# A change to a kernel

A Trainium2 kernel in Tile for eight cores. Each change is traced through the code before it is run; then its result is given, and at the end why.

## The inputs

From the reference program:

~~~python
kernel_name = 'mk_audio_tower_d1_tok_aud1d1024_r4_bf751c'
~~~

The reference program's inputs, by name, type and shape, before any split over the cores:

~~~text
x: bfloat16 [8, 120000]
L0_tok_W: bfloat16 [256, 80]
L0_tok_b: bfloat16 [256]
L0_tok_ln_gamma: bfloat16 [256]
L0_tok_ln_beta: bfloat16 [256]
L0_attn_Wq: bfloat16 [256, 256]
L0_attn_bq: bfloat16 [256]
L0_attn_Wk: bfloat16 [256, 256]
L0_attn_bk: bfloat16 [256]
L0_attn_Wv: bfloat16 [256, 256]
L0_attn_bv: bfloat16 [256]
L0_attn_Wo: bfloat16 [256, 256]
L0_attn_bo: bfloat16 [256]
L0_ffn_clip_x: bfloat16 [1]
L0_ffn_clip_down: bfloat16 [1]
L0_ffn_w_gate: bfloat16 [704, 256]
L0_ffn_w_up: bfloat16 [704, 256]
L0_ffn_w_down: bfloat16 [256, 704]
~~~

## The kernel

This version passes the check below. Parts that the changes do not touch are left out, as marked.

~~~python
import numpy as np
import ml_dtypes
import concourse.bass as bass
import concourse.tile as tile
from concourse import mybir
from concourse.libnrt import PhysicalAddress, get_dma_mask_from_physical, logical_to_physical_core_id
from concourse.kernels.custom_comms.mesh import tile_mesh_allgather_device
BF = mybir.dt.bfloat16
F32 = mybir.dt.float32
I8 = mybir.dt.int8
AF = mybir.ActivationFunctionType
ALU = mybir.AluOpType
AX = mybir.AxisListType
PSUM = bass.MemoryType.PSUM
ET_ = mybir.EngineType
OFFS = [1024, 512, 256, 128, 64, 32, 16, 8, 4, 2, 1, 0]
NT = 1500
NP = 1536
PAD = 64
GROUPS = [list(range(8))]
CH = [(0, 512), (512, 512), (1024, 476)]
LNEXP = "natural_log_exp_and_others"
RSQ = "abs_reciprocal_sqrt_and_small"
def input_shard_spec():
    return {"x": (("core_a", "core_b", "hbm"), None)}
def _consts():
    ident = np.eye(128, dtype=np.float32)
    cen = (np.eye(256) - 1.0 / 256).astype(np.float32).reshape(2, 128, 256).transpose(1, 0, 2).reshape(128, 512)
    e = np.zeros((128, 3, 32), np.float32)
    for tt in range(3):
        for p in range(128):
            e[p, tt, 8 * tt + p // 16] = 1
    ones = np.full((128, 128), 1.0 / 256, np.float32)
    st4 = np.tile(np.eye(32, dtype=np.float32), (4, 1))
    return np.concatenate([ident, cen, e.reshape(128, 96), ones, st4, ident * (NT - 12)], 1)
def kernel(tc, ins, outs):
    nc = tc.nc
    out = outs[0]
    mm = nc.tensor.matmul
# ... lines 40 to 43 left out
    vd = nc.dram_tensor("vd", [32 + NP, 256], BF)
    with tc.tile_pool(name="const", bufs=1) as cp, tc.tile_pool(name="act", bufs=1) as ap, tc.tile_pool(name="small", bufs=1) as sp:
        vp_cm = tc.tile_pool(name="v4p", bufs=1)
        vpool = vp_cm.__enter__()
        psA = tc.tile_pool(name="psA", bufs=1, space=PSUM)
        wkA = tc.tile_pool(name="wkA", bufs=2)
        pp = psA.__enter__()
        wk = wkA.__enter__()
        wsrc = cp.tile([128, 512], BF, name="wsrc")
        nc.vector.memset(wsrc[:], 0.0)
        nc.scalar.preload_act_table_set(RSQ)
        cst = cp.tile([128, cst_np.shape[1] - 128], BF, name="cst")
        idt = cp.tile([128, 128], BF, name="idt")
        xr = wk.tile([125, 12, 80], BF, name="xr", bufs=1)
# ... lines 58 to 61 left out
        E = cst[:, 512:608].rearrange("p (a b) -> p a b", a=3)
        ones = cst[:, 608:736]
        st4 = cst[:, 736:768]
        identz = cst[:, 768:896]
        waug = wk.tile([128, 2, 97], BF, name="waug", bufs=1)
# ... lines 67 to 70 left out
        vecs = cp.tile([128, 6, 2], BF, name="vecs")
        wr3 = wk.tile([128, 3, 2, 256], BF, name="wr3", bufs=1)
# ... lines 73 to 76 left out
        wro = cp.tile([128, 2, 256], BF, name="wro")
        nc.sync.dma_start(out=wro[:], in_=ins["L0_attn_Wo"][:, :].rearrange("(a p) f -> p a f", p=128))
        bvn = sp.tile([128, 2], BF, name="bvn")
        nc.sync.dma_start(out=bvn[:], in_=ins["L0_attn_bv"][:].rearrange("(a p) -> p a", p=128))
        wgu = cp.tile([128, 11, 256], BF, name="wgu")
# ... lines 82 to 84 left out
        wd = cp.tile([128, 2, 704], BF, name="wd")
        nc.sync.dma_start(out=wd[:], in_=ins["L0_ffn_w_down"][:, :].rearrange("(a p) f -> p a f", p=128))
        idf = cp.tile([128, 128], F32, name="idf")
        nc.sync.dma_start(out=idf[:], in_=idf_d[:, :])
        clips = cp.tile([128, 2], BF, name="clips")
        nc.sync.dma_start(out=clips[:, 0:1], in_=ins["L0_ffn_clip_x"][:].partition_broadcast(128))
        nc.sync.dma_start(out=clips[:, 1:2], in_=ins["L0_ffn_clip_down"][:].partition_broadcast(128))
        eps = cp.tile([128, 1], F32, name="eps")
        nc.vector.memset(eps[:], 1e-5)
        vec = cp.tile([128, 6, 2], F32, name="vec")
        gamma, beta, bk, bq, bo = [vec[:, i, :] for i in range(1, 6)]
        hT = ap.tile([128, 2, NT], BF, name="hT")
        aT = ap.tile([128, 2, NP], BF, name="aT")
        wT = {n: (cp if n == "o" else wk).tile([128, 2, 256], BF, name="wT_" + n, bufs=1) for n in "qkvo"}
        cwoT = cp.tile([128, 2, 256], BF, name="cwoT")
        wguT = cp.tile([128, 2, 11 * 128], BF, name="wguT")
        wdT = cp.tile([128, 6, 256], BF, name="wdT")
        sigf = sp.tile([128, 2], F32, name="sigf")
        sigt = sp.tile([128, 2], F32, name="sigt")
        def warm(o, k):
            for _ in range(k):
                mm(o, wsrc[:, 0:128], wsrc[:, 0 : o.shape[-1]], start=True, stop=True)
        def ln_chunks(pp, wk, src_fn, out_fn, wa=(0, 0, 0), wb=(0, 0, 0), acts=()):
            st = {}
            def A(t3):
                n = CH[t3][1]
                hc = [pp.tile([128, 512], F32, tag="hc", bufs=6, name=f"hc{c}") for c in range(2)]
                warm(hc[0][:], wa[t3])
                for c in range(2):
                    src_fn(t3, c, hc[c][:, 0:n])
                st[t3] = [hc]
            def B(t3):
                n = CH[t3][1]
                hc = list(st[t3][0])
                sq = wk.tile([128, 2, 512], BF, tag="sq", bufs=3, name="sq")
# ... lines 120 to 122 left out
                else:
                    hcb = wk.tile([128, 512], BF, tag="hcb", bufs=3, name="hcb")
# ... lines 125 to 128 left out
            def C(t3):
                n = CH[t3][1]
                sq = st[t3][2]
                vp = pp.tile([128, 512], F32, tag="aux", bufs=2, name="vp")
                warm(vp[:], wb[t3])
                for c in range(2):
                    mm(vp[:, 0:n], ones, sq[:, c, 0:n], start=(c == 0), stop=(c == 1))
                st[t3].append(vp)
            def R(t3):
                n = CH[t3][1]
                rs = wk.tile([128, 512], BF, tag="rs", bufs=3, name="rs")
                act(rs[:, 0:n], st[t3][3][:, 0:n], AF.Abs_reciprocal_sqrt, bias=eps[:])
                st[t3].append(rs)
            def O(t3):
                out_fn(t3, st[t3][1], st[t3][4])
            return A, B, C, R, O
        aux = lambda name="aux": pp.tile([128, 512], F32, tag="aux", bufs=2, name=name)
        xT = wk.tile([128, NT], BF, name="xT", bufs=1)
        nc.gpsimd.memset(xT[64:128, :], 0.0)
        nc.gpsimd.memset(xT[96:97, :], 1.0)
        xn = wk.tile([128, 2, NT], BF, name="xn", bufs=1)
        hn = wk.tile([128, 2, NT], BF, tag="hn", bufs=1, name="hn")
        def ln1_src(t3, c, o):
            s0, n = CH[t3]
            mm(o, wc[:, 128 * c : 128 * c + 128], xT[0:97, s0 : s0 + n], start=True, stop=True)
        def ln1_out(t3, hc, rs):
            s0, n = CH[t3]
            ss = slice(s0, s0 + n)
            for c in range(2):
                nc.vector.tensor_tensor(hn[:, c, ss], hc[c][:, 0:n], rs[:, 0:n], ALU.mult)
            for c in range(2):
                nc.vector.tensor_scalar(hn[:, c, ss], hn[:, c, ss], gamma[:, c : c + 1], beta[:, c : c + 1], ALU.mult, ALU.add)
        def ln2_out(t3, hc, rs):
            s0, n = CH[t3]
            nc.vector.tensor_tensor(xn[:, :, s0 : s0 + n], hT[:, :, s0 : s0 + n], rs[:, None, 0:n].to_broadcast((128, 2, n)), ALU.mult)
        def cen_src(t3, c, o):
            s0, n = CH[t3]
            for kk in range(2):
                mm(o, cen[:, kk, 128 * c : 128 * c + 128], hT[:, kk, s0 : s0 + n], start=(kk == 0), stop=(kk == 1))
        def gelu(t3):
            s0, n = CH[t3]
            act(hT[:, :, s0 : s0 + n], hn[:, :, s0 : s0 + n], AF.Gelu)
        wrop = cp.tile([128, 2, 256], BF, name="wrop")
        won = cp.tile([128, 2, 256], BF, name="won")
        bo2 = sp.tile([128, 2], F32, name="bo2")
        wneg = wk.tile([128, 3, 2], BF, tag="wneg", bufs=1, name="wneg")
        wab = cp.tile([128, 11], F32, name="wab")
        sgu = cp.tile([128, 11], F32, name="sgu")
        winv = cp.tile([128, 11], F32, name="winv")
        wdb = cp.tile([128, 2], F32, name="wdb")
        sd = cp.tile([128, 2], F32, name="sd")
        dinv = cp.tile([128, 2], F32, name="dinv")
        wfl = wr3[:].rearrange("p i a f -> p (i a) f")
        wfold = wk.tile([128, 6, 128], F32, name="wfold", bufs=1)
        wneg6 = wneg[:].rearrange("p i a -> p (i a)")
        def wsums():
            nc.gpsimd.tensor_tensor(wfold[:], wfl[:, :, 0:128], wfl[:, :, 128:256], ALU.add)
            w = 64
            while w:
                nc.gpsimd.tensor_tensor(wfold[:, :, 0:w], wfold[:, :, 0:w], wfold[:, :, w : 2 * w], ALU.add)
                w //= 2
            nc.gpsimd.tensor_scalar(wneg6, wfold[:, :, 0], -1.0 / 256, None, ALU.mult)
# ... lines 191 to 195 left out
        def wtrans_mm(i):
            pt = aux("ptw").rearrange("p (b f) -> p b f", b=2)
            for b in range(2):
                for a in range(2):
                    o = pt[:, b, 128 * a : 128 * a + 128]
                    mm(o, wr3[:, i, a, 128 * b : 128 * b + 128], ident, start=True, stop=False)
                    mm(o, wneg[:, i, a : a + 1].to_broadcast((128, 128)), ident, start=False, stop=True)
            ptws[i] = pt
        def wtrans_ev(i):
            pt, w = ptws[i], wT["kqv"[i]]
            if i == 2:
                for b in range(2):
                    nc.vector.tensor_copy(w[:, b, :].rearrange("p (c d h) -> p c h d", c=2, d=16), pt[:, b].rearrange("p (c h d) -> p c h d", c=2, h=8))
            else:
                nc.vector.tensor_copy(w[:], pt)
        def wabs(a, b):
            nc.vector.tensor_reduce(wab[:, a:b], wgu[:, a:b, :], AX.X, ALU.max, apply_absolute_value=True)
        def weights2(aux):
            pt = aux("ptw").rearrange("p (b f) -> p b f", b=2)
            for b in range(2):
                for a in range(2):
                    mm(pt[:, b, 128 * a : 128 * a + 128], wrop[:, a, 128 * b : 128 * b + 128], ident, start=True, stop=True)
            act(wT["o"][:], pt, AF.Copy)
            pt = aux("ptw").rearrange("p (b f) -> p b f", b=2)
            for b in range(2):
                for a in range(2):
                    mm(pt[:, b, :], wrop[:, a, 128 * b : 128 * b + 128], cen[:, a, :], start=(a == 0), stop=(a == 1))
            act(cwoT[:], pt, AF.Copy)
            ptn = aux("ptn")
            for b in range(2):
                for a in range(2):
                    mm(ptn[:, 256 * b + 128 * a : 256 * b + 128 * a + 128], wro[:, a, 128 * b : 128 * b + 128], ident, start=True, stop=True)
            act(won[:].rearrange("p a b -> p (a b)"), ptn[:], AF.Copy)
            pbv = aux("pbv")
            for c in range(2):
                for b in range(2):
                    mm(pbv[:, c : c + 1], won[:, b, 128 * c : 128 * c + 128], bvn[:, b : b + 1], start=(b == 0), stop=(b == 1))
            for c in range(2):
                act(bo2[:, c : c + 1], pbv[:, c : c + 1], AF.Identity, bias=bo[:, c : c + 1])
        A1, B1, C1, R1, O1 = ln_chunks(pp, wk, ln1_src, ln1_out, acts=(2,))
        A2, B2, C2, R2, O2 = ln_chunks(pp, wk, cen_src, ln2_out, wa=(3, 0, 0))
        with tc.manual_schedule(engines={ET_.Activation, ET_.PE, ET_.DVE}):
# ... lines 238 to 240 left out
            for g in range(3):
                pt = pp.tile([80, 4, 128], BF, tag="hc", bufs=6, name="pt")
                for j in range(4):
                    nc.tensor.transpose(pt[:, j, 0:125], xr[:, 4 * g + j, :], ident[0:125, 0:125])
                if g == 1:
                    act(xTv[:, 4 * g : 4 * g + 4, :], pt[:, :, 0:125], AF.Copy)
                else:
                    nc.vector.tensor_copy(xTv[:, 4 * g : 4 * g + 4, :], pt[:, :, 0:125])
            for kk in range(2):
                mm(wcp[0:97, 0:256], waug[:, kk, :], cen[:, kk, :], start=(kk == 0), stop=(kk == 1))
            wc = wk.tile([97, 256], BF, name="wc", bufs=1)
            act(wc[:], wcp[0:97, 0:256], AF.Copy)
            for t3 in range(3):
                A1(t3)
# ... lines 255 to 258 left out
            for t3 in range(3):
                C1(t3)
                R1(t3)
            wps = aux("wps")
            warm(wps[:], 12)
            wtrans_mm(0)
            wtrans_mm(1)
# ... lines 266 to 284 left out
            O2(0)
            wabs(0, 2)
            O2(1)
            O2(2)
            nc.scalar.preload_act_table_set(LNEXP)
        qT = vpool.tile([128, 2, NT], BF, name="qT")
        kT = vpool.tile([128, 2, PAD + NT], BF, name="kT")
        nc.gpsimd.memset(kT[:, :, 0:PAD], 0.0)
        vtok = vpool.tile([128, 12, 256], BF, name="vtok")
        nc.gpsimd.memset(vtok[64:128, 11, :], 0.0)
        zrow = sp.tile([32, 256], BF, name="zrow")
        nc.gpsimd.memset(zrow[:], 0.0)
        nc.sync.dma_start(out=vd[0:32, :], in_=zrow[:])
        pr0 = ap.tile([128, 4, NP], BF, name="pr0")
        for i in range(4):
            nc.gpsimd.memset(pr0[:, i, 0 : OFFS[i]], 0.0)
        def kq(c):
            for t3, (s0, w) in enumerate(CH):
                p = [pp.tile([128, 512], F32, tag="hc", bufs=6, name="pqk") for _ in range(2)]
                for i, n in enumerate("kq"):
                    for kk in range(2):
                        mm(p[i][:, 0:w], wT[n][:, kk, 128 * c : 128 * c + 128], xn[:, kk, s0 : s0 + w], start=(kk == 0), stop=(kk == 1))
                if c == 0:
                    nc.vector.tensor_scalar(kT[:, c, PAD + s0 : PAD + s0 + w], p[0][:, 0:w], bk[:, c : c + 1], None, ALU.add)
                else:
                    act(kT[:, c, PAD + s0 : PAD + s0 + w], p[0][:, 0:w], AF.Identity, bias=bk[:, c : c + 1])
                act(qT[:, c, s0 : s0 + w], p[1][:, 0:w], AF.Identity, bias=bq[:, c : c + 1])
        with tc.manual_schedule(engines={ET_.Activation, ET_.PE, ET_.DVE}):
            kq(0)
            for g in range(3):
                for h in range(2):
                    p = pp.tile([128, 2, 256], F32, tag="hc", bufs=6, name="pv")
# ... lines 317 to 320 left out
                            mm(p[0:n, j, :], xn[:, kk, 128 * t : 128 * t + n], wT["v"][:, kk, :], start=(kk == 0), stop=(kk == 1))
                    t = 4 * g + 2 * h
                    if t < 10:
                        act(vtok[:, t : t + 2, :], p[:], AF.Copy)
                    else:
                        act(vtok[:, 10, :], p[:, 0, :], AF.Copy)
                        act(vtok[0:92, 11, :], p[0:92, 1, :], AF.Copy)
                nc.sync.dma_start(out=vd[32 + 512 * g : 32 + 512 * g + 512, :].rearrange("(t p) f -> p t f", p=128), in_=vtok[:, 4 * g : 4 * g + 4, :])
            kq(1)
            wabs(2, 4)
        wkA.__exit__(None, None, None)
        psA.__exit__(None, None, None)
        psB = tc.tile_pool(name="psB", bufs=1, space=PSUM, side="left")
        pp = psB.__enter__()
        banks = {}
        def open_banks(c, name):
            if c in banks:
                banks[c].__exit__(None, None, None)
            cm = tc.tile_pool(name=name, bufs=1, space=PSUM, side=("left", "right")[c])
            banks[c] = cm
            return cm.__enter__()
        with tc.tile_pool(name="att", bufs=1) as at:
            aux = lambda shape=(128, 512), dt=F32, name="aux": pp.tile(list(shape), dt, tag="aux", bufs=2, name=name)
            POOL_QK = ((4, 8), (4, 8, 9, 10))
            v4 = [None] + [at.tile([128, 48, 256], BF, name=f"v4_{og}") for og in (1, 2)]
# ... lines 346 to 348 left out
                    nb = off // 32
                    if nb:
                        nc.gpsimd.memset(v4[og][32 * o : 32 * o + 32, 0:nb, :], 0.0)
                    r0 = 32 + 32 * nb - off
                    nc.sync.dma_start(out=v4[og][32 * o : 32 * o + 32, nb:48, :], in_=vd[r0 : r0 + 32 * (48 - nb), :].rearrange("(b i) f -> i b f", i=32))
            scs, prs, S, accs, puk = {}, {}, {0: {}, 1: {}}, {}, {}
            atoks = [[at.tile([128, 4, 128], BF, name=f"atok{c}{b}") for b in range(3)] for c in range(2)]
            g4s = [at.tile([128, 2, 4, 96], BF, name=f"g4_{c}") for c in range(2)]
            gts = [at.tile([128, 5, 96], BF, name=f"gt_{c}") for c in range(2)]
            vtB = at.tile([128, 256], BF, name="vtB")
            def prod(c, oi):
                og, i = oi // 4, oi % 4
                if (c, og) not in prs:
                    prs[c, og] = pr0 if og == 0 else vpool.tile([128, 4, NP], BF, tag="pr", bufs=3, name="pr")
                o = OFFS[oi]
                lo = o if o >= 128 else 0
                eng = nc.gpsimd if oi in POOL_QK[c] else nc.vector
                eng.tensor_tensor(prs[c, og][:, i, lo:NT], qT[:, c, lo:NT], kT[:, c, PAD + lo - o : PAD + NT - o], ALU.mult)
            def score(c, og):
                if c not in scs:
                    scs[c] = open_banks(c, f"sc{c}").tile([128, 3, 512], F32, name="sc")
                sc, pr = scs[c], prs[c, og]
                for tt in range(3):
                    for j in range(4):
                        t = 3 * j + tt
                        n = 128 if t < 11 else 92
                        mm(sc[32 * j : 32 * j + 32, og, :].rearrange("p (o n) -> p o n", o=4)[:, :, 0:n], E[:, tt, :], pr[:, :, 128 * t : 128 * t + n], start=(tt == 0), stop=(tt == 2), skip_group_check=True)
            def sm_max(c):
                sc = scs[c]
                mx = at.tile([128, 128], F32, tag="mx", bufs=2, name="mx")
                nc.vector.tensor_reduce(mx[:], sc[:].rearrange("p g (o t) -> p t (g o)", o=4), AX.X, ALU.max)
                mneg = at.tile([128, 128], BF, tag="mneg", bufs=2, name="mneg")
                nc.vector.tensor_scalar(mneg[:], mx[:], 0.0, -1.0, ALU.max, ALU.mult)
                ee = at.tile([128, 13, 128], BF, tag="ee", bufs=2, name="ee")
                act(ee[:, 12, :], mneg[:], AF.Exp, scale=0.25)
                for og in range(3):
                    mm(sc[:, og, :], ident, mneg[:, None, :].to_broadcast((128, 4, 128)), start=False, stop=True, skip_group_check=True)
                for og in range(3):
                    act(ee[:, 4 * og : 4 * og + 4, :].rearrange("p a b -> p (a b)"), sc[:, og, :], AF.Exp, scale=0.25)
                zp = aux(name="zp")
                mm(zp[:, 0:128], identz, ee[:, 12, :], start=True, stop=False)
                for o in range(12):
                    mm(zp[:, 0:128], ident, ee[:, o, :], start=False, stop=(o == 11))
                lz = at.tile([128, 128], F32, tag="lz", bufs=2, name="lz")
                act(lz[:], zp[:, 0:128], AF.Ln)
                rz = at.tile([128, 128], BF, tag="rz", bufs=2, name="rz")
                S[c]["rz_act"] = act(rz[:], lz[:], AF.Exp, scale=-1.0)
                S[c].update(ee=ee, rz=rz)
            def sm_diff(c):
                ee = S[c]["ee"]
                dd = at.tile([128, 12, 128], BF, tag="dd", bufs=1, name="dd")
                nc.vector.tensor_tensor(dd[:], ee[:, 0:12, :], ee[:, 12:13, :].to_broadcast((128, 12, 128)), ALU.subtract)
                S[c]["dd"] = dd
            def sm_norm(c):
                ee, rz, dd = S[c]["ee"], S[c]["rz"], S[c]["dd"]
                g = at.tile([128, 12, 128], BF, tag="g", bufs=2, name="g")
                g0 = at.tile([128, 128], BF, tag="g0", bufs=2, name="g0")
                nc.vector.tensor_tensor(g[:, 0:4, :], dd[:, 0:4, :], rz[:, None, :].to_broadcast((128, 4, 128)), ALU.mult)
                nc.vector.tensor_tensor(g0[:], ee[:, 12, :], rz[:], ALU.mult)
                for og in (2, 1):
                    nc.vector.tensor_tensor(
                        g[:, 4 * og : 4 * og + 4, :].rearrange("p a b -> p (a b)").rearrange("p (s o i) -> p o s i", s=4, o=4),
                        dd[:, 4 * og : 4 * og + 4, :].rearrange("p o (s i) -> p o s i", s=4),
                        rz[:].rearrange("p (s i) -> p s i", s=4)[:, None].to_broadcast((128, 4, 4, 32)),
                        ALU.mult,
                    )
                gf = g[:].rearrange("p a b -> p (a b)")
                pgs = aux((128, 5, 4, 32), BF, "pg0")
                for i in range(5):
                    nc.tensor.transpose(pgs[:, i].rearrange("p j x -> p (j x)"), g0[:] if i == 4 else g[:, i, :], ident)
                act(gts[c][:].rearrange("p o (j x) -> p o j x", j=4), pgs[:, :, :, 0:24], AF.Copy)
                for og in (2, 1):
                    pgs = aux((128, 4, 4, 32), BF, "pgs")
                    for s in range(4):
                        nc.tensor.transpose(pgs[:, s].rearrange("p j x -> p (j x)"), gf[:, 512 * og + 128 * s : 512 * og + 128 * s + 128], ident)
                    S[c]["g4_act"] = act(g4s[c][:, og - 1].rearrange("p s (j x) -> p s j x", j=4), pgs[:, :, :, 0:24], AF.Copy)
            def gb(ap_):
                nt = ap_.shape[-1] // 8
                return ap_.rearrange("p (t h) -> p t h", h=8)[:, :, None, :].to_broadcast((128, nt, 16, 8))
            def uniform(c):
                un = at.tile([128, 12, 16, 8], BF, tag="un", bufs=1, name="un")
                nc.gpsimd.tensor_tensor(un[:], vtB[:, 128 * c : 128 * c + 128].rearrange("p (d h) -> p d h", d=16)[:, None].to_broadcast((128, 12, 16, 8)), gb(gts[c][:, 4, :]), ALU.mult)
                S[c]["un"] = un[:].rearrange("p t d h -> p (t d h)")
            def uniform_acc(c):
                for b in range(3):
                    mm(accs[c][b][:], ident, S[c]["un"][:, 512 * b : 512 * b + 512], start=False, stop=False, skip_group_check=True)
            def pv_far(c, oi):
                m = OFFS[oi] // 128
                first = c not in accs
                if first:
                    b_ = open_banks(c, f"acc{c}")
                    accs[c] = [b_.tile([128, 512], F32, name=f"acc{b}") for b in range(3)]
                u = at.tile([128, 12, 16, 8], BF, tag="uf", bufs=3, name="uf")
                nc.vector.tensor_tensor(u[:, m:12], vtok[:, 0 : 12 - m, 128 * c : 128 * c + 128].rearrange("p t (d h) -> p t d h", d=16), gb(gts[c][:, oi, 8 * m : 96]), ALU.mult)
                uf = u[:].rearrange("p t d h -> p (t d h)")
                for b in range(3):
                    lo = max(128 * m, 512 * b)
                    if lo < 512 * b + 512:
                        mm(accs[c][b][:, lo - 512 * b : 512], ident, uf[:, lo : 512 * b + 512], start=first, stop=False, skip_group_check=True)
            def pv_mul(c, og, s, eng, b=None):
                if (c, og) not in puk:
                    puk[c, og] = vpool.tile([128, 4, NP], BF, tag="pr", bufs=3, name="pus")
                t = slice(0, 12) if b is None else slice(4 * b, 4 * b + 4)
                eng.tensor_tensor(
                    puk[c, og][:, s, :].rearrange("p (t d h) -> p t d h", t=12, d=16)[:, t],
                    v4[og][:].rearrange("p (t s) (c d h) -> p s c t d h", s=4, c=2, d=16)[:, s, c, t],
                    gb(g4s[c][:, og - 1, s, :])[:, t],
                    ALU.mult,
                )
            def pv_acc(c, *ogs, bs=(0, 1, 2)):
                for b in bs:
                    for og, s in ogs:
                        mm(accs[c][b][32 * s : 32 * s + 32, :], st4, puk[c, og][:, s, 512 * b : 512 * b + 512], start=False, stop=(og == 1), skip_group_check=True)
            def pv_evac(c, b, eng):
                o = atoks[c][b][:].rearrange("p t x -> p (t x)")
                if eng is None:
                    act(o, accs[c][b][:], AF.Copy)
                else:
                    eng.tensor_copy(o, accs[c][b][:])
            def pv_tr(c, b, eng):
                pt = aux((128, 4, 128), BF, "pta")
                for t in range(4):
                    nc.tensor.transpose(pt[:, t, :], atoks[c][b][:, t, :], ident)
                o = aT[:, c, 512 * b : 512 * b + 512]
                if eng is None:
                    act(o, pt[:].rearrange("p t x -> p (t x)"), AF.Copy)
                else:
                    eng.tensor_copy(o, pt[:].rearrange("p t x -> p (t x)"))
            hcs, L = {}, []
            def ln3_h(t3, c):
                s0, n = CH[t3]
                k = 2 * t3 + c
                if k // 3 == len(L):
                    b_ = open_banks(k // 3, f"L{k // 3}")
                    L.append([b_.tile([128, 512], F32, name=f"L{b}") for b in range(3)])
                o = L[k // 3][k % 3]
                hcs[t3, c] = o
                for kk in range(2):
                    mm(o[:, 0:n], cen[:, kk, 128 * c : 128 * c + 128], hT[:, kk, s0 : s0 + n], start=(kk == 0), stop=False)
            def ln3_a(t3, c):
                s0, n = CH[t3]
                o = hcs[t3, c]
                mm(o[:, 0:n], cwoT[:, 0, 128 * c : 128 * c + 128], aT[:, 0, s0 : s0 + n], start=False, stop=False)
            def ln3_pre(t3, c):
                ln3_h(t3, c)
                ln3_a(t3, c)
            def ln3_last(t3, c):
                s0, n = CH[t3]
                mm(hcs[t3, c][:, 0:n], cwoT[:, 1, 128 * c : 128 * c + 128], aT[:, 1, s0 : s0 + n], start=False, stop=True)
            wq8 = at.tile([128, 11, 256], I8, name="wq8")
            wd8 = sp.tile([128, 2, 704], I8, name="wd8")
            def f_h(c, t3):
                s0, n = CH[t3]
                act(hT[:, c, s0 : s0 + n], hT[:, c, s0 : s0 + n], AF.Identity, bias=bo2[:, c : c + 1])
            def f_q8(a):
                act(wq8[:, a, :], wgu[:, a, :], AF.Copy, scale=winv[:, a : a + 1])
            def f_qb(a, b):
                nc.gpsimd.tensor_copy(wgu[:, a:b, :], wq8[:, a:b, :])
            def f_d(a):
                nc.gpsimd.tensor_scalar(wd8[:, a, :], wd[:, a, :], dinv[:, a : a + 1], None, ALU.mult)
                nc.gpsimd.tensor_scalar(wd[:, a, :], wd8[:, a, :], sd[:, a : a + 1], None, ALU.mult)
            V, P = nc.vector, nc.gpsimd
            with tc.manual_schedule(engines={ET_.DVE, ET_.Pool}):
                for og in (1, 0, 2):
                    for i in range(4):
                        prod(0, 4 * og + i)
                    score(0, og)
                prod(1, 4)
                weights2(lambda name: aux(name=name))
                for t3 in range(3):
                    for c in range(2):
                        f_h(c, t3)
                wabs(4, 8)
                prod(1, 5)
                sm_max(0)
                prod(1, 6)
                vtp = aux(name="vtp")
                for t in range(12):
                    n = 128 if t < 11 else 92
                    mm(vtp[:, 0:256], ones[0:n, :], vtok[0:n, t, :], start=(t == 0), stop=(t == 11))
                act(vtB[:], vtp[:, 0:256], AF.Copy, scale=256.0)
                prod(1, 7)
                score(1, 1)
                for i in range(4):
                    prod(1, i)
                score(1, 0)
                prod(1, 8)
                prod(1, 9)
                prod(1, 10)
                wabs(8, 11)
                nc.vector.tensor_scalar(sgu[:], wab[:], 1.0 / 127, None, ALU.mult)
                nc.vector.reciprocal(winv[:], sgu[:])
                for a in range(2):
                    nc.vector.tensor_reduce(wdb[:, a : a + 1], wd[:, a], AX.X, ALU.max, apply_absolute_value=True)
                sm_diff(0)
                nc.vector.tensor_scalar(sd[:], wdb[:], 1.0 / 127, None, ALU.mult)
                nc.vector.reciprocal(dinv[:], sd[:])
                sm_norm(0)
                with tc.issue_after(S[0]["g4_act"].ins):
                    for a in range(6):
                        f_q8(a)
                prod(1, 11)
                score(1, 2)
                uniform(0)
                pv_far(0, 3)
                sm_max(1)
                pv_far(0, 2)
                pv_far(0, 1)
                pv_far(0, 0)
                uniform_acc(0)
                pv_mul(0, 2, 2, P)
                pv_mul(0, 2, 0, V)
                pv_mul(0, 2, 1, V)
                sm_diff(1)
                pv_acc(0, (2, 0), (2, 1), (2, 2))
                pv_mul(0, 2, 3, P)
                pv_mul(0, 1, 0, V)
                sm_norm(1)
                with tc.issue_after(S[1]["g4_act"].ins):
                    nc.scalar.preload_act_table_set(RSQ)
                pv_mul(0, 1, 1, V)
                pv_acc(0, (1, 0), (2, 3))
                pv_mul(0, 1, 2, V)
                pv_acc(0, (1, 1), (1, 2))
                pv_mul(0, 1, 3, P)
                pv_acc(0, (1, 3))
                uniform(1)
                for oi in (3, 2, 1, 0):
                    pv_far(1, oi)
                for b in range(3):
                    pv_evac(0, b, None)
                for b in range(3):
                    pv_tr(0, b, None)
                with tc.issue_after(S[1]["g4_act"].ins):
                    for a in range(6, 11):
                        f_q8(a)
                uniform_acc(1)
                pv_mul(1, 2, 0, V)
                pv_mul(1, 2, 3, P)
                pv_mul(1, 2, 1, V)
                pv_mul(1, 2, 2, V)
                ln3_h(0, 0)
            xn3 = pr0[:, 0:2, 0:NT]
            am3 = sp.tile([128, 3], F32, name="am3")
            st3 = {}
            def B3(t3, c, copy=False):
                n = CH[t3][1]
                sq = st3.setdefault(t3, {"sq": pr0[:, 2:4, 512 * t3 : 512 * t3 + 512]})["sq"]
                if copy:
                    hcb = sp.tile([128, 512], BF, name="hcb3")
                    nc.vector.tensor_copy(hcb[:, 0:n], hcs[t3, c][:, 0:n])
                    nc.vector.tensor_tensor(sq[:, c, 0:n], hcb[:, 0:n], hcb[:, 0:n], ALU.mult)
                    hcs[t3, c] = hcb
                else:
                    act(sq[:, c, 0:n], hcs[t3, c][:, 0:n], AF.Square)
            def C3(t3):
                n = CH[t3][1]
                vp = aux(name="vp")
                for c in range(2):
                    mm(vp[:, 0:n], ones, st3[t3]["sq"][:, c, 0:n], start=(c == 0), stop=(c == 1))
                st3[t3]["vp"] = vp
            def R3(t3):
                n = CH[t3][1]
                rs = sp.tile([128, 512], BF, name=f"rs3_{t3}")
                act(rs[:, 0:n], st3[t3]["vp"][:, 0:n], AF.Abs_reciprocal_sqrt, bias=eps[:])
                st3[t3]["rs"] = rs
            def O3(t3):
                s0, n = CH[t3]
                for c in range(2):
                    nc.vector.tensor_tensor(xn3[:, c, s0 : s0 + n], hcs[t3, c][:, 0:n], st3[t3]["rs"][:, 0:n], ALU.mult)
            def am_(t3):
                s0, n = CH[t3]
                nc.vector.tensor_reduce(am3[:, t3 : t3 + 1], xn3[:, :, s0 : s0 + n], AX.XY, ALU.max, apply_absolute_value=True)
            def f_gt(b, a0):
                a1 = min(a0 + 4, 11)
                pt = aux((128, 4, 128), BF, "ptg")
                for a in range(a0, a1):
                    nc.tensor.transpose(pt[:, a - a0, :], wgu[:, a, 128 * b : 128 * b + 128], ident)
                act(wguT[:, b, 128 * a0 : 128 * a1].rearrange("p (a x) -> p a x", x=128), pt[:, 0 : a1 - a0, :], AF.Copy)
            with tc.manual_schedule(engines={ET_.Activation, ET_.PE, ET_.DVE, ET_.Pool}):
                for b in range(3):
                    for s in range(3):
# ... lines 631 to 649 left out
                B3(0, 0)
                B3(0, 1, copy=True)
                pv_tr(1, 1, None)
                pv_tr(1, 2, V)
# ... lines 654 to 676 left out
                nc.scalar.preload_act_table_set("silu_and_others")
                act(sigt[:], clips[:], AF.Tanh, scale=0.5)
                for a in (8, 0, 4):
                    for b in range(2):
                        f_gt(b, a)
                am_(2)
            for c in range(2):
                banks[c].__exit__(None, None, None)
            psB.__exit__(None, None, None)
        vp_cm.__exit__(None, None, None)
        with tc.tile_pool(name="wkB", bufs=2) as wk, tc.tile_pool(name="late", bufs=1) as lp:
            psC = tc.tile_pool(name="psC", bufs=1, space=PSUM)
            pp = psC.__enter__()
            aux = lambda shape=(128, 512), dt=F32, name="aux": pp.tile(list(shape), dt, tag="aux", bufs=2, name=name)
            nc.vector.tensor_scalar(sigf[:], sigt[:], 0.5, 0.5, ALU.mult, ALU.add)
            bp_mm = [None]
            def chip_max(am, tag):
                ev = sp.tile([128, 8, 1], F32, name="ev" + tag)
                tile_mesh_allgather_device(tc, ev[:], am, "R p f -> S p R f", replica_groups=GROUPS)
                m1 = sp.tile([128, 1], F32, name="m1" + tag)
                nc.vector.tensor_reduce(m1[:], ev[:, :, 0], AX.X, ALU.max)
                bp = aux((128, 128), F32, "bp")
                bp_mm[0] = mm(bp[:], m1[:, 0:1].to_broadcast((128, 128)), idf[:], start=True, stop=True)
                gm = sp.tile([128, 1], F32, name="gm" + tag)
                nc.vector.tensor_reduce(gm[:], bp[:], AX.X, ALU.max)
                return gm
            def f_dt(ic):
                pt = aux((128, 2, 256), BF, "ptd")
                for i in range(2):
                    m = 128 if ic + i < 5 else 64
                    for a in range(2):
                        nc.tensor.transpose(pt[0:m, i, 128 * a : 128 * a + 128], wd[:, a, 128 * (ic + i) : 128 * (ic + i) + m], ident)
                if ic < 4:
                    act(wdT[:, ic : ic + 2, :], pt[:], AF.Copy)
                else:
                    act(wdT[:, 4, :], pt[:, 0, :], AF.Copy)
                    act(wdT[0:64, 5, :], pt[0:64, 1, :], AF.Copy)
            am = sp.tile([128, 1], F32, name="am")
            nc.vector.tensor_reduce(am[:], am3[:], AX.X, ALU.max)
            xq = lp.tile([128, 2, NP], BF, name="xq")
            hr = lp.tile([128, 6, 6, 256], BF, name="hr")
            M = lp.tile([128, 2, 512], BF, name="M")
            nc.vector.memset(hr[64:128, :, 5, :], 0.0)
            nc.vector.memset(xq[:, :, NT:NP], 0.0)
            nc.vector.memset(M[:], 0.0)
            gm = chip_max(am[:], "x")
            sx = sp.tile([128, 1], F32, name="sx")
            nc.vector.tensor_scalar(sx[:], gm[:], sigf[:, 0:1], 1.0 / 127, ALU.mult, ALU.mult)
            ix = sp.tile([128, 1], F32, name="ix")
            nc.vector.reciprocal(ix[:], sx[:])
            sxgu = sp.tile([128, 11], F32, name="sxgu")
            nc.vector.tensor_scalar(sxgu[:], sgu[:], sx[:, 0:1], None, ALU.mult)
            h2t = lp.tile([128, 12, 256], BF, name="h2t")
            def residual_tokens():
                nc.gpsimd.memset(h2t[64:128, 11, :], 0.0)
                for g in range(3):
                    p = pp.tile([128, 4, 256], F32, tag="hc", bufs=3, name="ph")
                    for j in range(4):
# ... lines 735 to 737 left out
                        for kk in range(2):
                            mm(p[0:n, j, :], aT[:, kk, ts], wT["o"][:, kk, :], start=(kk == 0), stop=False, skip_group_check=True)
                        for kk in range(2):
                            mm(p[0:n, j, 128 * kk : 128 * kk + 128], hT[:, kk, ts], ident, start=False, stop=(kk == 1), skip_group_check=True)
                    if g < 2:
                        act(h2t[:, 4 * g : 4 * g + 4, :], p[:], AF.Copy)
                    else:
                        act(h2t[:, 8:11, :], p[:, 0:3, :], AF.Copy)
                        act(h2t[0:92, 11, :], p[0:92, 3, :], AF.Copy)
            def quant_x(t3):
                s0, n = CH[t3]
                x8 = wk.tile([128, 2, 512], I8, tag="x8", name="x8")
                if t3 == 0:
                    nc.vector.tensor_scalar(x8[:, 0, 0:n], xn3[:, 0, s0 : s0 + n], ix[:, 0:1], None, ALU.mult)
                    act(x8[:, 1, 0:n], xn3[:, 1, s0 : s0 + n], AF.Copy, scale=ix[:, 0:1])
                    nc.vector.tensor_copy(xq[:, 0, s0 : s0 + n], x8[:, 0, 0:n])
                    nc.vector.tensor_copy(xq[:, 1, s0 : s0 + n], x8[:, 1, 0:n])
                else:
                    nc.gpsimd.tensor_scalar(x8[:, :, 0:n], xn3[:, :, s0 : s0 + n], ix[:, 0:1], None, ALU.mult)
                    nc.gpsimd.tensor_copy(xq[:, :, s0 : s0 + n], x8[:, :, 0:n])
            hm = sp.tile([128, 3], F32, name="hm")
            def up(t3, ic):
                p = pp.tile([128, 2, 512], F32, tag="hc", bufs=3, name="gu")
                ss = slice(512 * t3, 512 * t3 + 512)
                for i in range(2 if ic < 5 else 1):
                    a = 5 * i + ic if ic < 5 else 10
                    for kk in range(2):
                        mm(p[:, i, :], wguT[:, kk, 128 * a : 128 * a + 128], xq[:, kk, ss], start=(kk == 0), stop=(kk == 1))
                si = wk.tile([128, 512], BF, tag="si", bufs=3, name="si")
                o = hr[:, 2 * t3 : 2 * t3 + 2, ic, :]
                if ic < 5:
                    act(si[:], p[:, 0, :], AF.Silu, scale=sxgu[:, ic : ic + 1])
                    nc.vector.scalar_tensor_tensor(o, p[:, 1, :].rearrange("p (a b) -> p a b", a=2), sxgu[:, 5 + ic : 6 + ic], si[:].rearrange("p (a b) -> p a b", a=2), ALU.mult, ALU.mult)
                else:
                    act(si[0:64, :], p[0:64, 0, :], AF.Silu, scale=sxgu[0:64, 10:11])
                    nc.vector.scalar_tensor_tensor(o[0:64], p[64:128, 0, :].rearrange("p (a b) -> p a b", a=2), sxgu[64:128, 10:11], si[0:64, :].rearrange("p (a b) -> p a b", a=2), ALU.mult, ALU.mult)
            def abs_max(t3, a, b):
                ab = wk.tile([128, 2, 2, 256], BF, tag="ab", bufs=3, name="ab")
                h_ = hr[:, 2 * t3 : 2 * t3 + 2, a : a + 6 : 5, :] if b == 5 else hr[:, 2 * t3 : 2 * t3 + 2, a : b + 1, :]
                act(ab[:], h_, AF.Abs)
                return lambda: nc.vector.tensor_tensor(M[:], M[:], ab[:].rearrange("p a b c -> p a (b c)"), ALU.max)
            seq = [(t3, ic) for t3 in range(3) for ic in (5, 0, 1, 2, 3, 4)]
            pairs = {0: (0, 5), 2: (1, 2), 4: (3, 4)}
            with tc.manual_schedule(engines={ET_.DVE, ET_.PE, ET_.Activation}):
                wps = pp.tile([128, 2, 512], F32, tag="hc", bufs=3, name="wps")
                with tc.issue_after(bp_mm[0].ins):
                    warm(wps[:, 0, :], 4)
                quant_x(0)
                quant_x(1)
                quant_x(2)
                abs_at, max_at = {}, {}
                Mv = M[:].rearrange("p a b -> p (a b)")
                for i, (t3, ic) in enumerate(seq):
                    if i == 17:
                        nc.vector.tensor_tensor(Mv[:, 0:512], Mv[:, 0:512], Mv[:, 512:1024], ALU.max)
                    up(t3, ic)
                    if i in max_at:
# ... lines 795 to 798 left out
                    if i == 15:
                        ab15 = wk.tile([128, 2, 2, 256], BF, tag="ab", bufs=3, name="ab15")
                    if ic in pairs and i < 15:
                        abs_at[i + (2 if i < 13 else 1)] = (t3, *pairs[ic])
                    if i == 16:
                        act(ab15[:], hr[:, 4:6, 1:3, :], AF.Abs)
                        nc.vector.tensor_reduce(hm[:, 1:2], hr[:, 4:6, 3, :], AX.XY, ALU.max, apply_absolute_value=True)
                nc.vector.tensor_reduce(hm[:, 2:3], hr[:, 4:6, 4, :], AX.XY, ALU.max, apply_absolute_value=True)
                av = ab15[:].rearrange("p a b c -> p (a b c)")
                nc.vector.tensor_tensor(av[:, 0:512], av[:, 0:512], av[:, 512:1024], ALU.max)
                nc.vector.tensor_tensor(av[:, 0:512], av[:, 0:512], Mv[:, 0:512], ALU.max)
                nc.vector.tensor_tensor(av[:, 0:256], av[:, 0:256], av[:, 256:512], ALU.max)
                nc.vector.tensor_reduce(hm[:, 0:1], av[:, 0:256], AX.X, ALU.max)
                residual_tokens()
                for ic in (0, 2, 4):
                    f_dt(ic)
                wps = pp.tile([128, 2, 512], F32, tag="hc", bufs=3, name="wps")
                warm(wps[:, 0, :], 3)
            hm2 = sp.tile([128, 1], F32, name="hm2")
            nc.vector.tensor_reduce(hm2[:], hm[:], AX.X, ALU.max)
            gh = chip_max(hm2[:], "h")
            sh = sp.tile([128, 1], F32, name="sh")
            nc.vector.tensor_scalar(sh[:], gh[:], sigf[:, 1:2], 1.0 / 127, ALU.mult, ALU.mult)
            ih = sp.tile([128, 1], F32, name="ih")
            nc.vector.reciprocal(ih[:], sh[:])
            PCS = [(t, 1) for t in range(12)]
            NPC = len(PCS)
            fin = [lp.tile([128, n, 256], BF, name=f"fin{k}") for k, (t, n) in enumerate(PCS)]
            gath = [lp.tile([128, 8, n, 256], BF, name=f"gath{k}") for k, (t, n) in enumerate(PCS)]
            dns = {}
            def down(k):
                t0, tn = PCS[k]
                h8 = wk.tile([128, 6, 256], I8, tag="h8", bufs=3, name="h8")
                hq = wk.tile([128, 6, 256], BF, tag="hq", bufs=3, name="hq")
                if tn == 2:
                    v = lambda ap_, a, b: ap_[:, a:b, :].rearrange("p a b -> p (a b)")
                    src, nd = hr[:, t0 // 2], 3
                else:
                    v = lambda ap_, a, b: ap_[:, a:b, 0:128]
                    src, nd = hr[:, t0 // 2, :, 128 * (t0 % 2) : 128 * (t0 % 2) + 128], 4
                nc.vector.tensor_scalar(v(h8, 0, nd), v(src, 0, nd), ih[:, 0:1], None, ALU.mult)
                act(v(h8, nd, 6), v(src, nd, 6), AF.Copy, scale=ih[:, 0:1])
# ... lines 841 to 843 left out
                p = pp.tile([128, 2, 256], F32, tag="aux", bufs=2, name="dn")
# ... lines 845 to 852 left out
            def finish(k):
                t0, tn = PCS[k]
                p = dns[k]
                n = min(128, NT - 128 * t0)
                nc.vector.scalar_tensor_tensor(fin[k][0:n], p[0:n, 0:tn, :], sh[0:n, 0:1], h2t[0:n, t0 : t0 + tn, :], ALU.mult, ALU.add)
# ... lines 858 to 880 left out
                def own(k):
                    for j in range(PCS[k][1]):
                        t0 = 128 * (PCS[k][0] + j)
                        n = min(128, NT - t0)
                        nc.sync.dma_start(out=out[0, t0 : t0 + n, :], in_=fin[k][0:n, j, :])
# ... lines 886 to 895 left out
~~~

## The check

Each version is built for the chip and then run in the instruction-level simulator with its race detector on. The run must end, and the outputs must be finite and agree with the reference within bounds. A version can fail by a data race, a semaphore race, a deadlock, NaN or inf, wrong values, a read of memory that it has not written, or a refusal by the build. The simulator fills memory that was never written with NaN and refuses most reads of bytes that still belong to an earlier tile. Tile gives a tile its slot at its first write; tiles of one tag take their slots in the order in which the code first writes them, while other ready work may be reordered; a deadlock over slots is found when the kernel is built.

## Change 1, to the kernel above

~~~diff
--- before.py
+++ after.py
@@ -298,6 +298,14 @@
         pr0 = ap.tile([128, 4, NP], BF, name="pr0")
         for i in range(4):
             nc.gpsimd.memset(pr0[:, i, 0 : OFFS[i]], 0.0)
+        vtB = vpool.tile([128, 256], BF, name="vtB")
+        wgab = vpool.tile([128, 9, 256], BF, name="wgab")
+        wdab = vpool.tile([128, 2, 704], BF, name="wdab")
+        def fold(t, n, k, o):
+            for _ in range(k):
+                n //= 2
+                nc.vector.tensor_tensor(t[:, :, 0:n], t[:, :, 0:n], t[:, :, n : 2 * n], ALU.max)
+            nc.vector.tensor_reduce(o, t[:, :, 0:n], AX.X, ALU.max)
         def kq(c):
             for t3, (s0, w) in enumerate(CH):
                 p = [pp.tile([128, 512], F32, tag="hc", bufs=6, name="pqk") for _ in range(2)]
@@ -327,7 +335,13 @@
                         act(vtok[0:92, 11, :], p[0:92, 1, :], AF.Copy)
                 nc.sync.dma_start(out=vd[32 + 512 * g : 32 + 512 * g + 512, :].rearrange("(t p) f -> p t f", p=128), in_=vtok[:, 4 * g : 4 * g + 4, :])
             kq(1)
-            wabs(2, 4)
+            vtp = aux("vtp")
+            for t in range(12):
+                n = 128 if t < 11 else 92
+                mm(vtp[:, 0:256], ones[0:n, :], vtok[0:n, t, :], start=(t == 0), stop=(t == 11))
+            act(wgab[:], wgu[:, 2:11, :], AF.Abs)
+            act(vtB[:], vtp[:, 0:256], AF.Copy, scale=256.0)
+            act(wdab[:], wd[:], AF.Abs)
         wkA.__exit__(None, None, None)
         psA.__exit__(None, None, None)
         psB = tc.tile_pool(name="psB", bufs=1, space=PSUM, side="left")
@@ -355,7 +369,6 @@
             atoks = [[at.tile([128, 4, 128], BF, name=f"atok{c}{b}") for b in range(3)] for c in range(2)]
             g4s = [at.tile([128, 2, 4, 96], BF, name=f"g4_{c}") for c in range(2)]
             gts = [at.tile([128, 5, 96], BF, name=f"gt_{c}") for c in range(2)]
-            vtB = at.tile([128, 256], BF, name="vtB")
             def prod(c, oi):
                 og, i = oi // 4, oi % 4
                 if (c, og) not in prs:
@@ -384,7 +397,7 @@
                 for og in range(3):
                     mm(sc[:, og, :], ident, mneg[:, None, :].to_broadcast((128, 4, 128)), start=False, stop=True, skip_group_check=True)
                 for og in range(3):
-                    act(ee[:, 4 * og : 4 * og + 4, :].rearrange("p a b -> p (a b)"), sc[:, og, :], AF.Exp, scale=0.25)
+                    S[c]["exp"] = act(ee[:, 4 * og : 4 * og + 4, :].rearrange("p a b -> p (a b)"), sc[:, og, :], AF.Exp, scale=0.25)
                 zp = aux(name="zp")
                 mm(zp[:, 0:128], identz, ee[:, 12, :], start=True, stop=False)
                 for o in range(12):
@@ -515,39 +528,34 @@
                     score(0, og)
                 prod(1, 4)
                 weights2(lambda name: aux(name=name))
-                for t3 in range(3):
-                    for c in range(2):
-                        f_h(c, t3)
-                wabs(4, 8)
                 prod(1, 5)
                 sm_max(0)
+                hs = [(c, t3) for t3 in range(3) for c in range(2)]
+                for k, g in ((0, "exp"), (3, "rz_act")):
+                    with tc.issue_after(S[0][g].ins):
+                        for c, t3 in hs[k : k + 3]:
+                            f_h(c, t3)
                 prod(1, 6)
-                vtp = aux(name="vtp")
-                for t in range(12):
-                    n = 128 if t < 11 else 92
-                    mm(vtp[:, 0:256], ones[0:n, :], vtok[0:n, t, :], start=(t == 0), stop=(t == 11))
-                act(vtB[:], vtp[:, 0:256], AF.Copy, scale=256.0)
                 prod(1, 7)
                 score(1, 1)
-                for i in range(4):
-                    prod(1, i)
+                sm_diff(0)
+                prod(1, 0)
+                prod(1, 1)
+                sm_norm(0)
+                prod(1, 2)
+                prod(1, 3)
                 score(1, 0)
-                prod(1, 8)
-                prod(1, 9)
-                prod(1, 10)
-                wabs(8, 11)
+                for oi in (8, 9, 10, 11):
+                    prod(1, oi)
+                fold(wgab, 256, 3, wab[:, 2:11])
                 nc.vector.tensor_scalar(sgu[:], wab[:], 1.0 / 127, None, ALU.mult)
                 nc.vector.reciprocal(winv[:], sgu[:])
-                for a in range(2):
-                    nc.vector.tensor_reduce(wdb[:, a : a + 1], wd[:, a], AX.X, ALU.max, apply_absolute_value=True)
-                sm_diff(0)
-                nc.vector.tensor_scalar(sd[:], wdb[:], 1.0 / 127, None, ALU.mult)
-                nc.vector.reciprocal(dinv[:], sd[:])
-                sm_norm(0)
                 with tc.issue_after(S[0]["g4_act"].ins):
                     for a in range(6):
                         f_q8(a)
-                prod(1, 11)
+                fold(wdab, 704, 3, wdb[:])
+                nc.vector.tensor_scalar(sd[:], wdb[:], 1.0 / 127, None, ALU.mult)
+                nc.vector.reciprocal(dinv[:], sd[:])
                 score(1, 2)
                 uniform(0)
                 pv_far(0, 3)
@@ -563,6 +571,9 @@
                 pv_acc(0, (2, 0), (2, 1), (2, 2))
                 pv_mul(0, 2, 3, P)
                 pv_mul(0, 1, 0, V)
+                with tc.issue_after(S[1]["rz_act"].ins):
+                    for a in range(6, 11):
+                        f_q8(a)
                 sm_norm(1)
                 with tc.issue_after(S[1]["g4_act"].ins):
                     nc.scalar.preload_act_table_set(RSQ)
@@ -579,9 +590,6 @@
                     pv_evac(0, b, None)
                 for b in range(3):
                     pv_tr(0, b, None)
-                with tc.issue_after(S[1]["g4_act"].ins):
-                    for a in range(6, 11):
-                        f_q8(a)
                 uniform_acc(1)
                 pv_mul(1, 2, 0, V)
                 pv_mul(1, 2, 3, P)
@@ -688,6 +696,7 @@
             psC = tc.tile_pool(name="psC", bufs=1, space=PSUM)
             pp = psC.__enter__()
             aux = lambda shape=(128, 512), dt=F32, name="aux": pp.tile(list(shape), dt, tag="aux", bufs=2, name=name)
+            wps = pp.tile([128, 2, 512], F32, tag="hc", bufs=3, name="wps")
             nc.vector.tensor_scalar(sigf[:], sigt[:], 0.5, 0.5, ALU.mult, ALU.add)
             bp_mm = [None]
             def chip_max(am, tag):
@@ -712,13 +721,14 @@
                     act(wdT[:, 4, :], pt[:, 0, :], AF.Copy)
                     act(wdT[0:64, 5, :], pt[0:64, 1, :], AF.Copy)
             am = sp.tile([128, 1], F32, name="am")
-            nc.vector.tensor_reduce(am[:], am3[:], AX.X, ALU.max)
+            amr = nc.vector.tensor_reduce(am[:], am3[:], AX.X, ALU.max)
             xq = lp.tile([128, 2, NP], BF, name="xq")
             hr = lp.tile([128, 6, 6, 256], BF, name="hr")
             M = lp.tile([128, 2, 512], BF, name="M")
-            nc.vector.memset(hr[64:128, :, 5, :], 0.0)
-            nc.vector.memset(xq[:, :, NT:NP], 0.0)
-            nc.vector.memset(M[:], 0.0)
+            with tc.issue_after(amr.ins):
+                nc.vector.memset(hr[64:128, :, 5, :], 0.0)
+                nc.vector.memset(xq[:, :, NT:NP], 0.0)
+                nc.vector.memset(M[:], 0.0)
             gm = chip_max(am[:], "x")
             sx = sp.tile([128, 1], F32, name="sx")
             nc.vector.tensor_scalar(sx[:], gm[:], sigf[:, 0:1], 1.0 / 127, ALU.mult, ALU.mult)
@@ -779,7 +789,6 @@
             seq = [(t3, ic) for t3 in range(3) for ic in (5, 0, 1, 2, 3, 4)]
             pairs = {0: (0, 5), 2: (1, 2), 4: (3, 4)}
             with tc.manual_schedule(engines={ET_.DVE, ET_.PE, ET_.Activation}):
-                wps = pp.tile([128, 2, 512], F32, tag="hc", bufs=3, name="wps")
                 with tc.issue_after(bp_mm[0].ins):
                     warm(wps[:, 0, :], 4)
                 quant_x(0)
~~~

### Trace

1. The diff, hunk by hunk.
 - Three `vpool` tiles are added (`vtB`, `wgab`, `wdab`) along with a helper `fold`.
 - After `kq(1)`, `wabs(2, 4)` gives way to the `vtp` matmuls (tag `aux` of `psA`), two ACT `Abs` passes and the `vtB` copy.
 - `vtB` leaves pool `at`.
 - `sm_max` records `S[c]["exp"]`.
 - The attention block is reordered: `f_h` goes behind ACT instructions, `sm_diff(0)`/`sm_norm(0)` move earlier, and `fold` replaces the reductions of `wgu` and `wd`.
 - `f_q8(6..10)` moves before `sm_norm(1)`.
 - `wps` (tag `hc` of `psC`) is requested earlier.
 - Three memsets go behind `amr`.

2. `fold(wgab, 256, 3, wab[:, 2:11])`. The trips use n = 128, 64 and 32. The first writes columns 0:128 from 0:128 and 128:256, and the last writes 0:32 from 0:32 and 32:64. The reduce reads [128, 9, 32] and writes [128, 9]. Output and first input coincide exactly, so there is no shifted overlap. For `wdab` the widths are 352, 176 and 88, giving [128, 2] into `wdb`. Maximum over bf16 absolute values does not round, so both results equal the old ones.

3. Is every column of `wab` written before `sgu` reads it? `wabs(0, 2)` remains in the first block and fills 0:2, and `fold` fills 2:11. `act(wgab[:], wgu[:, 2:11, :], AF.Abs)` writes all nine rows, and `act(wdab[:], wd[:], AF.Abs)` writes both. Later writes to `wgu` by `f_qb` and to `wd` by `f_d` are dependencies that Tile tracks. `Abs` is one of the cheap functions the ScalarE page of the Trainium skill places in every table set, so the earlier LNEXP load does not spoil it.

4. `vtp` in phase A. `aux("vtp")` is the first lambda, taking a name and using `pp` = `psA`. Twelve matmuls accumulate into 256 fp32 columns, 1 KiB of a 2 KiB bank. t=0 starts, t=5 adds 128 rows, t=11 uses 92 rows and stops. `vtok[0:92, 11, :]` is written by `act(vtok[0:92, 11, :], p[0:92, 1, :], AF.Copy)`. The evacuation precedes `psA.__exit__`, and `uniform` reads `vtB` from the still-open `vpool`. These accesses are ordered.

5. Could the reordered block form a cycle over `pr` (three slots)? First writes come as (0,1), (0,2), (1,1), then (1,2) at `prod(1, 8)`, which needs (0,1) released by `score(0, 1)`, long before. `puk[0,2]` needs (0,2), `puk[0,1]` needs (1,1), and `puk[1,2]` needs (1,2) after `score(1, 2)`. Each of those scores is earlier in the code. `prod(1, 0)` on `pr0` follows the `score(0, 0)` reads. No cycle is visible.

6. PSUM in the block: `sc0` and `sc1` take three banks each and `aux` two, eight in all. Removing `vtp` from the second `aux` sequence leaves, up to `sm_norm(0)`, `weights2`'s four, `zp`, then `pg0` and two `pgs`, each evacuated by ACT before a slot returns. `acc0` opens at `pv_far(0, 3)`, after `sm_max(0)` has read `sc0`.

7. The `issue_after` edges. `S[0]["exp"]`, `S[0]["rz_act"]` and `S[1]["rz_act"]` are all set by a `sm_max` traced before the block that names them. `f_h` covers three pairs behind each of two anchors, six in total, (0,0) to (1,2). Its first printed `hT` reader afterwards is `ln3_h(0, 0)`. `f_q8(0)` needs `winv`, which DVE makes after `fold`, and none of the DVE work in front of it waits on `f_q8`. These close forward in program order.

8. `wps` is only a handle at its new place; its first write is still `warm(wps[:, 0, :], 4)` behind `bp_mm`. The memsets behind `amr` precede the printed uses of `xq`, `hr` and `M`, and run on the same DVE as `amr`.

9. Space: do the new tiles fit while `at` is open? Growth is 512 + 4608 + 2816 in `vpool` less 512 in `at`, net 7424 bytes per partition. Totals follow, padded to 32 bytes.
 - `cp`, large tiles: `wsrc` 1024, `cst` 1792, `idt` 256, `wro` 1024, `wgu` 5632, `wd` 2816, `idf` 512, `wT_o` 1024, `cwoT` 1024, `wguT` 5632, `wdT` 3072, `wrop` 1024, `won` 1024. With small tiles of 448, this is 26304.
 - `ap`: 6016 + 6144 + 12288 = 24448.
 - `sp`: `rs3` 3072, `wd8` 1408, `hcb3` 1024, `zrow` 512, small ones 640, so 6656.
 - `vpool`: `qT` 6016, `kT` 6272, `vtok` 6144, `pr` 3 × 12288 = 36864, new 7936, so 63232.

10. Pool `at` after the change: `v4` 49152, `mx` 1024, `mneg` 512, `ee` 6656, `lz` 1024, `rz` 512, `dd` 3072, `g` 6144, `g0` 512, `atok` 6144, `g4` 3072, `gt` 1920, `un` 3072, `uf` 9216, `wq8` 2816. The sum is 94848.

11. All five pools are open together: 26304 + 24448 + 6656 + 63232 + 94848 = 215488 bytes. The SBUF page gives 224 KiB active less 16 KiB of descriptor scratch, about 208 KiB, which is 212992. The new total is 2496 bytes above it. The old total, 208064, sat 4928 below, which agrees with the passing kernel, and the growth of 7424 exceeds that slack.

12. Could part of the sum be absent? `wkA` is closed and not counted. `wdT` and some small `sp` tiles are written only after `at` closes, about 3.6 KB. If pools claimed bytes only as tiles are first written, the total would fall just under the limit. A pool holds `bufs` slots per tag, so reservation over the pool's life is the likelier reading. Left-out lines could add tiles but not remove any of those counted.

13. Weighing. Arithmetic, ordering, slots and first writes close. The fault found is space: three tiles in a pool that stays open beside `at` push the printed total past usable SBUF, which the build would meet before anything runs. The remaining doubt is whether late-written tiles count and how exact 208 KiB is. The forecast is a refusal by the build for lack of SBUF space, with a pass as the alternative.

Verdict before the run: the build refuses it (chance of passing: 42 in 100).

### Result

The version was refused by the build.

~~~text
ValueError: Not enough space for pool "att" with 92.625 kb per partition, max_allocated=0 in MemoryType.SB. There was 90.03125 kb per partition left
Pool allocated at kernel.py:409
~~~

## Trying a fix

Step 11 found this fault. The message's 92.625 kb is step 10's 94848 bytes for pool `att`; 90.03125 kb left is 92192, so 2656 are missing. `wdab` dies at its fold and `wq8` is equally large, so one `vpool` slot can serve both.

~~~diff
--- before.py
+++ after.py
@@ -301,5 +301,5 @@
         vtB = vpool.tile([128, 256], BF, name="vtB")
         wgab = vpool.tile([128, 9, 256], BF, name="wgab")
-        wdab = vpool.tile([128, 2, 704], BF, name="wdab")
+        wdab = vpool.tile([128, 2, 704], BF, tag="wdq", bufs=1, name="wdab")
         def fold(t, n, k, o):
             for _ in range(k):
@@ -509,5 +509,5 @@
                 s0, n = CH[t3]
                 mm(hcs[t3, c][:, 0:n], cwoT[:, 1, 128 * c : 128 * c + 128], aT[:, 1, s0 : s0 + n], start=False, stop=True)
-            wq8 = at.tile([128, 11, 256], I8, name="wq8")
+            wq8 = vpool.tile([128, 11, 256], I8, tag="wdq", bufs=1, name="wq8")
             wd8 = sp.tile([128, 2, 704], I8, name="wd8")
             def f_h(c, t3):
@@ -551,10 +551,10 @@
                 nc.vector.tensor_scalar(sgu[:], wab[:], 1.0 / 127, None, ALU.mult)
                 nc.vector.reciprocal(winv[:], sgu[:])
+                fold(wdab, 704, 3, wdb[:])
+                nc.vector.tensor_scalar(sd[:], wdb[:], 1.0 / 127, None, ALU.mult)
+                nc.vector.reciprocal(dinv[:], sd[:])
                 with tc.issue_after(S[0]["g4_act"].ins):
                     for a in range(6):
                         f_q8(a)
-                fold(wdab, 704, 3, wdb[:])
-                nc.vector.tensor_scalar(sd[:], wdb[:], 1.0 / 127, None, ALU.mult)
-                nc.vector.reciprocal(dinv[:], sd[:])
                 score(1, 2)
                 uniform(0)
~~~

`att` falls by 2816 to 92032 bytes against 92192 left, and `vpool` does not grow: 160 bytes spare. `wq8` now waits for the last read of `wdab`, a DVE reduce that is traced earlier and needs no `f_q8`, so no slot cycle arises. The DVE order is unchanged. What remains is a second fault in the reordered block, hidden by the refusal, perhaps in left-out lines; a pass is likelier. Chance of passing: 79 in 100.

The patched version passed the check.

The pass confirms that `att` now fits; the patched version was not run on a chip. The patch cures the fault. It gives up an overlap: of the two folds, `f_q8(0)` to `f_q8(5)` needed only that of `wgab`, through `winv`, and now also wait for the fold of `wdab`. No run tested the move of that fold alone, so its need is not proven. `wgab`, also dead after its fold, still holds 4608 bytes that another tile could share.

## Why change 1 failed

A pool's whole size must fit beside the pools already open; the refusal, raised as the pool is allocated, shows this. Before the change `att` needed 95360 bytes of 100128, a slack of 4768. The change added 7936 bytes to `vpool` and took only 512 out of `att`, a growth of 7424 that the slack could not hold.

On a chip. The build refuses this version, so no program exists and nothing reaches a chip.

The trace in hindsight. The forecast was right, for the right cause. Steps 9 to 11 decided it.

Step 11 is off twice: "2496 bytes above it" is 2656 by the message, and "4928 below" is 4768. The printed tiles come to 120640 bytes outside `att`, while the message with 208 KiB implies 120800. The 160 bytes between them likely lie in how exact the page's 208 KiB is.

Step 12's doubt is settled: tiles written late, such as `wdT`, did not rescue the total. Its choice of reservation was right. The pass of the patched version agrees, since taking 2816 bytes out of `att` was enough.

To carry over. When a change adds scratch tiles to a pool that stays open beside a large one, add up every open pool in bytes with all tags and bufs, late-written tiles included, and compare the growth with the slack left.
